# A change to a kernel

A Trainium2 kernel in raw Bass. Each change is traced through the code before it is run; then its result is given, and at the end why.

## The inputs

From the reference program:

~~~python
kernel_name = 'mk_lm_tower_d1_tok_ids1024_r4_716155'
~~~

The reference program's inputs, by name, type and shape:

~~~text
x: int32 [16, 128]
mask_BS_i1_0: int32 [16, 128]
L0_tok_word_emb: float32 [30522, 256]
L0_tok_pos_emb: float32 [128, 256]
L0_tok_type_emb: float32 [2, 256]
L0_tok_gamma: float32 [256]
L0_tok_beta: float32 [256]
L0_attn_Wk: float32 [256, 256]
L0_attn_Wq: float32 [256, 256]
L0_attn_Wv: float32 [256, 256]
L0_attn_Wo: float32 [256, 256]
L0_attn_bo: float32 [256]
L0_attn_kln_w: float32 [16]
L0_attn_kln_b: float32 [16]
L0_attn_qln_w: float32 [16]
L0_attn_qln_b: float32 [16]
L0_ffn_gate_w: float32 [8, 256]
L0_ffn_expert_bias: float32 [8]
L0_ffn_w1: float32 [8, 256, 704]
L0_ffn_w2: float32 [8, 704, 256]
L0_ffn_w3: float32 [8, 256, 704]
~~~

## The kernel

This version passes the check below. Parts that the changes do not touch are left out, as marked.

~~~python
from contextlib import ExitStack
import concourse.bass as bass
import concourse.mybir as mybir
P = 128
B = 16
D = 256
DK = D // P
H = 16
HD = D // H
HP = 32
GROUPS = H * HP // P
RG = P // HP
E = 8
F = 704
FH = F // 2
FK = -(-F // P)
FT = F - (FK - 1) * P
TOK = B * P
TOPK = 2
NT = (TOK * TOPK + E * (P - 1)) // P
NTP = NT + 2
RB = TOK // P
TROWS = E * RB + NTP - TOK * TOPK // P
NEG = -1.0e30
WARM_START, WARM_FIRST, WARM_EXPERTS = 32, 14, 12
QK_BANK, VY_BANK, T_BANK, O_BANK = 4, 5, 6, 7
GATE_AT, RANK_AT = 320, 288
def spread(ap, axis, count):
    ap = ap.unsqueeze(axis)
    shape = list(ap.shape)
    shape[axis] = count
    return ap.broadcast_to(shape)
def build_tower(nc, ids, types, word, rows, w_qkv, w_o, head_cols, gate_t, w1, w3, w2, out):
    f32, bf16, i32, u32 = mybir.dt.float32, mybir.dt.bfloat16, mybir.dt.int32, mybir.dt.uint32
    ALU, ACT, AX = mybir.AluOpType, mybir.ActivationFunctionType, mybir.AxisListType
    x2_dram = nc.dram_tensor("x2_rows", (TOK, D), f32).ap()
    table = nc.dram_tensor("slot_table", (TROWS * P, 2), f32).ap()
    ctx = ExitStack()
    with ctx:
        def sb(name, shape, dt=f32):
            return ctx.enter_context(nc.sbuf_tensor(name, shape, dt))
        def sem(name):
            return ctx.enter_context(nc.semaphore(name))
        w13_sb = sb("w13_sb", [P, E, DK, 2 * F])
        w2_sb = sb("w2_sb", [P, E, FK, D])
        h_all = sb("h_all", [P, B, D])
        wo_sb = sb("wo_sb", [P, DK, D])
        rows_sb = sb("rows_sb", [P, 6, D])
        ebias = sb("ebias", [P, E])
        gate_sb = sb("gate_sb", [P, DK, E])
        cols_sb = sb("cols_sb", [P, 4])
        ids_sb = sb("ids_sb", [P, B], i32)
        types_sb = sb("types_sb", [P, B], i32)
        typesf = sb("typesf", [P, B])
        ident = sb("ident", [P, P])
        identb = sb("identb", [P, P], bf16)
        upper = sb("upper", [P, P], bf16)
# ... lines 58 to 64 left out
        tcol = sb("tcol", [P, 1])
        zeros = sb("zeros", [P, TOPK])
        x_in = [sb(f"x_in{p}", [P, D]) for p in range(2)]
        x_base = sb("x_base", [P, D])
        tmp = sb("tmp", [P, D])
        st6 = sb("st6", [P, 3, 6])
        mv = sb("mv", [P, 3, 2])
        veps = sb("veps", [P, 3])
        rstd = sb("rstd", [P, 3])
        a_n = [sb(f"a_n{p}", [P, D]) for p in range(2)]
        aT = [sb(f"aT{p}", [P, DK, P]) for p in range(2)]
        v_aug = [sb(f"v_aug{p}", [P, H, HP]) for p in range(2)]
        o_raw = sb("o_raw", [P, GROUPS * P])
        ss = sb("ss", [P, 2 * H])
        sse = sb("sse", [P, 2 * H])
        rqk = sb("rqk", [P, 2 * H])
        qkn = sb("qkn", [P, 2 * H, HP])
        nmax = sb("nmax", [P, H])
        work = [sb(f"work{p}", [P, 4 * 512]) for p in range(2)]
        rden = sb("rden", [P, H])
        oT = sb("oT", [P, DK, P])
        x2 = [sb(f"x2_{p}", [P, D]) for p in range(2)]
        x2T = sb("x2T", [P, DK, P])
        gneg = sb("gneg", [P, 1])
        gexp = sb("gexp", [P, E])
        gsum = sb("gsum", [P, 1])
# ... lines 91 to 111 left out
        er = sb("er", [1, 2, NTP])
        er_i = sb("er_i", [1, NTP], i32)
        dest = sb("dest", [P, 2, NTP])
        dest_i = sb("dest_i", [P, NTP], i32)
        src_i = sb("src_i", [P, NTP], i32)
        slot_score = sb("slot_score", [P, NTP])
        src_c = [sb(f"src_c{p}", [P, 1], i32) for p in range(2)]
        dst_c = [sb(f"dst_c{p}", [P, 1], i32) for p in range(2)]
        PS = ctx.enter_context(nc.psum_tensor("PS", [P, 8, 512], f32))
        wqkv_sb = w2_sb[:, E - 1, :, :].rearrange("p k d -> p (k d)").rearrange("p (k n) -> p k n", k=DK)
        prep = o_raw[:, 0:2 * DK * H]
        late = w13_sb[:, E - 1, :, :].rearrange("p k n -> p (k n)")
        qT, kT = ([late[:, (2 * i + p) * 512:(2 * i + p + 1) * 512].rearrange("p (g s) -> p g s", s=P)
                   for p in range(2)] for i in range(2))
        sq = late[:, 2048:2560]
        o_n = rows_sb[:, 1, :]
        over = work[1][:, 0:E * RB].rearrange("p (e j) -> p e j", e=E)
        le8 = work[1][0:1, 128:128 + NTP * E].rearrange("p (t e) -> p t e", e=E)
        trow = work[1][0:NTP, 512:512 + 2 * P].rearrange("p (s c) -> p s c", c=2)
        pos_t0, type_diff = rows_sb[:, 0, :], rows_sb[:, 2, :]
        gamma, beta, bo = rows_sb[:, 3, :], rows_sb[:, 4, :], rows_sb[:, 5, :]
        probs, probsT = work[0], work[1]
        init_rows = work[0][:, 0:2 * P].rearrange("p (s c) -> p s c", c=2)
        zero_rows = work[1][:, 0:D]
        late_ranks, counts = PS[:, QK_BANK, 0:E], PS[:, QK_BANK, E:2 * E]
        def part(p, at, n):
            return work[p][:, at:at + n]
        XG, XT, HH, HT = 0, 256, 512, 512 + F
        hT_sb = [part(p, HT, FK * P).rearrange("p (k s) -> p k s", k=FK) for p in range(2)]
        h_sb = [part(p, HH, F) for p in range(2)]
        xg_sb = [part(p, XG, D) for p in range(2)]
        xT_sb = [part(p, XT, D).rearrange("p (k s) -> p k s", k=DK) for p in range(2)]
        y_sb = x_in
        ld_ids, ld_first, ld_small = sem("ld_ids"), sem("ld_first"), sem("ld_small")
        ld_qkv, ld_rest, ld_ffn = sem("ld_qkv"), sem("ld_rest"), sem("ld_ffn")
        pool_const, pool_step = sem("pool_const"), sem("pool_step")
        prep_done, prep_step = sem("prep_done"), sem("prep_step")
        table_init = sem("table_init")
        gathered = [sem(f"gathered{p}") for p in range(2)]
        pool_chain, dve_chain = sem("pool_chain"), sem("dve_chain")
        x_base_ready, x_summed, pool_bo = sem("x_base_ready"), sem("x_summed"), sem("pool_bo")
        var_e, var_a, var_f, var_qk = sem("var_e"), sem("var_a"), sem("var_f"), sem("var_qk")
        rstd_e, rstd_a, rstd_f, rstd_qk = sem("rstd_e"), sem("rstd_a"), sem("rstd_f"), sem("rstd_qk")
        x_used, a_ready = sem("x_used"), sem("a_ready")
        chosen_ready, slot_ready = sem("chosen_ready"), sem("slot_ready")
        aT_ps, aT_ready, qk_done, v_done, v_ready, sq_ready = (
            sem("aT_ps"), sem("aT_ready"), sem("qk_done"), sem("v_done"), sem("v_ready"), sem("sq_ready"))
        qkn_ready, q_ps, k_ps, q_ready, k_ready = (
            sem("qkn_ready"), sem("q_ps"), sem("k_ps"), sem("q_ready"), sem("k_ready"))
        s_done, max_done, exp_done = sem("s_done"), sem("max_done"), sem("exp_done")
        probsT_ps, probsT_ready, pv_done, o_ready = (
            sem("probsT_ps"), sem("probsT_ready"), sem("pv_done"), sem("o_ready"))
        o_raw_ready, o_back = sem("o_raw_ready"), sem("o_back")
        oT_ps, oT_ready, wo_done = sem("oT_ps"), sem("oT_ready"), sem("wo_done")
        x2_ready, x2T_ps, x2T_ready = sem("x2_ready"), sem("x2T_ps"), sem("x2T_ready")
        x2_stored = [sem(f"x2_stored{p}") for p in range(2)]
        gate_done, gneg_ready, gexp_ready = sem("gate_done"), sem("gneg_ready"), sem("gexp_ready")
        rank_done, sum_ready = sem("rank_done"), sem("sum_ready")
        scattered = [sem(f"scattered{p}") for p in range(2)]
        counts_done, rowi_ready, route_step, er_ready = (
            sem("counts_done"), sem("rowi_ready"), sem("route_step"), sem("er_ready"))
        trow_loaded, tab_tr, slots_ready, slots_read = (
            sem("trow_loaded"), sem("tab_tr"), sem("slots_ready"), sem("slots_read"))
        xg_loaded = [sem(f"xg_loaded{p}") for p in range(2)]
        xs_ready, xT_tr, xT_ready = sem("xs_ready"), sem("xT_tr"), sem("xT_ready")
        w13_done, silu_ready, hh_ready = sem("w13_done"), sem("silu_ready"), sem("hh_ready")
        hT_tr, hT_a_ready, hT_v_ready = sem("hT_tr"), sem("hT_a_ready"), sem("hT_v_ready")
        w2_done, y_ready = sem("w2_done"), sem("y_ready")
        y_stored = [sem(f"y_stored{p}") for p in range(2)]
        h_stored = sem("h_stored")
        block = ctx.enter_context(nc.Block())
        def wait(eng, s, n):
            if isinstance(n, int):
                n = min(n, B)
                if n <= 0:
                    return
            eng.wait_ge(s, n)
        def chain(eng, s):
            k = [0]
            def link(ins):
                k[0] += 1
                ins.then_inc(s, 1)
                eng.wait_ge(s, k[0])
            def clear():
                eng.sem_clear(s)
            return link, clear
        AHEAD, BEHIND = 4, 3
        LOOP = 4
        def valid(t):
            return not isinstance(t, int) or 0 <= t < B
        def half(j, p, ahead):
            return j + (p + ahead) // 2
        def attention(eng, step):
            for t in range(-AHEAD, LOOP):
                step(t, t % 2, t // 2)
            with eng.Fori(LOOP // 2, (B - AHEAD) // 2) as j:
                for p in range(2):
                    step(2 * j + p, p, j)
            for t in range(B - AHEAD, B + BEHIND):
                step(t, t % 2, t // 2)
        def experts(eng, first, loop_first, step):
            for t in range(first, loop_first):
                step(t, t % 2, (t - 1) // 2)
            with eng.Fori((loop_first - 1) // 2, (NT - 1) // 2) as j:
                for i in range(2):
                    step(2 * j + 1 + i, 1 - i, j)
        @block.sync
        def _(sp):
            sp.dma_start(ids_sb[:, :], ids).then_inc(ld_ids, 16)
            sp.dma_start(types_sb[:, :], types).then_inc(ld_first, 16)
            sp.dma_start(rows_sb[:, 0, :], rows[0:P, :]).then_inc(ld_first, 16)
            sp.dma_start(rows_sb[:, 1:3, :],
                         spread(rows[P:P + 2, :], 0, P)).then_inc(ld_first, 16)
            sp.dma_start(rows_sb[:, 3:6, :],
                         spread(rows[P + 2:P + 5, :], 0, P)).then_inc(ld_small, 16)
            sp.dma_start(ebias[:, :], spread(rows[P + 5, 0:E], 0, P)).then_inc(ld_small, 16)
            sp.dma_start(cols_sb[:, :], head_cols).then_inc(ld_small, 16)
            sp.wait_ge(pool_const, 1)
            sp.dma_start(table[0:P * P, :].rearrange("(r s) c -> r (s c)", s=P),
                         init_rows.rearrange("p s c -> p (s c)")).then_inc(table_init, 16)
            sp.dma_start(table[P * P:TROWS * P, :].rearrange("(r s) c -> r (s c)", s=P),
                         init_rows[0:TROWS - P].rearrange("p s c -> p (s c)")).then_inc(table_init, 16)
            sp.dma_start(out[TOK:TOK + P, :], zero_rows).then_inc(table_init, 16)
            expert_at = dict(zip((*range(LOOP), *range(B - AHEAD, B + BEHIND)), range(E - 1)))
            def load_expert(e):
                sp.dma_start(w13_sb[:, e, :, 0:F], w1[e].rearrange("(k p) n -> p k n", p=P)).then_inc(ld_ffn, 16)
                sp.dma_start(w13_sb[:, e, :, F:2 * F], w3[e].rearrange("(k p) n -> p k n", p=P)).then_inc(ld_ffn, 16)
                sp.dma_start(w2_sb[:, e, 0:FK - 1, :],
                             w2[e, 0:F - FT].rearrange("(k p) n -> p k n", p=P)).then_inc(ld_ffn, 16)
                sp.dma_start(w2_sb[0:FT, e, FK - 1, :], w2[e, F - FT:F]).then_inc(ld_ffn, 16)
            def step(t, p, j):
                u = t - 2
                if valid(u):
                    sp.wait_ge(x2_ready, u + 1)
                    sp.dma_start(x2_dram[bass.ds(u * P, P), :], x2[p][:, :]).then_inc(x2_stored[p], 16)
                    sp.dma_start(out[bass.ds(u * P, P), :],
                                 h_all[:, bass.ds(u, 1), :].rearrange("p o d -> p (o d)")).then_inc(h_stored, 16)
                if isinstance(t, int) and t in expert_at:
                    sp.wait_ge(x_summed, min(t + AHEAD, B))
                    load_expert(expert_at[t])
            attention(sp, step)
            sp.wait_ge(v_done, B)
            sp.wait_ge(var_qk, B)
            sp.wait_ge(s_done, RG * B)
            load_expert(E - 1)
        @block.gpsimd
        def _(pool):
            g = nc.gpsimd
            k = [0]
            def link(ins):
                k[0] += 1
                ins.then_inc(pool_step, 1)
                pool.wait_ge(pool_step, k[0])
# ... lines 265 to 269 left out
            def constants_1():
                link(g.memset(ident[:, :], 0.0))
                link(g.affine_select(out=ident[:, :], in_=ident[:, :], compare_op=ALU.not_equal, fill=1.0,
                                     base=0, pattern=[[-1, P]], channel_multiplier=1))
                g.tensor_copy(identb[:, :], ident[:, :])
                for p in range(2):
                    g.memset(v_aug[p][:, :, HD:HP], 1.0)
                g.memset(qkn[:, :, :], 0.0).then_inc(pool_const, 1)
            def constants_2():
                g.memset(mask[:, :], 0.0)
# ... lines 280 to 291 left out
                g.memset(chosen_sum[0][:, :], 0.0)
                g.memset(zeros[:, :], 0.0).then_inc(pool_const, 1)
            pool.wait_ge(ld_ids, 16)
            def gather(u, p, link):
                wait(pool, x_used, u - 1)
                link(g.tensor_copy(idx[p][:, :], ids_sb[:, bass.ds(u, 1)]))
                g.indirect_dma_start(x_in[p][:, :], None, word,
                                     bass.IndirectOffsetOnAxis(idx[p][:, :], 0)).then_inc(gathered[p], 16)
            def qk_power(u):
                pool.wait_ge(var_qk, u + 1)
                g.tensor_tensor(rqk[:, :], sse[:, :], neghalf[:, :], ALU.pow).then_inc(rstd_qk, 1)
# ... lines 303 to 354 left out
            g.indirect_dma_start(trow[:, :, :].rearrange("t s c -> t (s c)"), None,
                                 table.rearrange("(r s) c -> r (s c)", s=P),
                                 bass.IndirectOffsetOnAxis(rowi[0:NTP, :], 0)).then_inc(trow_loaded, 16)
            pool.wait_ge(slots_ready, 1)
            for p in range(2):
                pool.wait_ge(x2_stored[p], 16 * B // 2)
            pool.wait_ge(h_stored, 16 * B)
            def gather_tile(t, p, link):
                link(g.tensor_copy(src_c[p][:, :], src_i[:, bass.ds(t, 1)]))
                g.indirect_dma_start(xg_sb[p], None, x2_dram,
                                     bass.IndirectOffsetOnAxis(src_c[p][:, :], 0)).then_inc(xg_loaded[p], 16)
            def scatter(t, p, link):
                pool.wait_ge(y_ready, t + 1)
                link(g.tensor_copy(dst_c[p][:, :], dest_i[:, bass.ds(t, 1)]))
                g.indirect_dma_start(out, bass.IndirectOffsetOnAxis(dst_c[p][:, :], 0), y_sb[p][:, :],
                                     None, compute_op=ALU.add).then_inc(y_stored[p], 16)
            def step(t, p, j):
                link, clear = chain(pool, pool_chain)
                pool.wait_ge(xT_tr, t + 1)
                pool.wait_ge(xg_loaded[p], 16 * (j + 2 - p))
                gather_tile(t + 2, p, link)
                if not isinstance(t, int) or t > 2:
                    pool.wait_ge(y_stored[1 - p], 16 * j)
                if not isinstance(t, int) or t > 1:
                    pool.wait_ge(y_stored[p], 16 * (j + 1 - p))
                scatter(t - 1, 1 - p, link)
                clear()
# ... lines 382 to 395 left out
        def _(act):
# ... lines 397 to 401 left out
            def exponentials(t, banks):
                for r in banks:
                    act.wait_ge(max_done, RG * t + r + 1)
                    for g in range(GROUPS):
                        c = r * GROUPS + g
                        last = a.activation(probs[:, c * P:(c + 1) * P], PS[:, r, g * P:(g + 1) * P], ACT.Exp,
                                            bias=nmax[:, c:c + 1])
                    last.then_inc(exp_done, 1)
            def transposed(t, banks):
                for r in banks:
                    act.wait_ge(probsT_ps, RG * t + r + 1)
                    a.activation(probsT[:, r * 512:(r + 1) * 512], PS[:, r, :], ACT.Copy).then_inc(probsT_ready, 1)
            def step(t, p, j):
                def outputs_out(u):
                    act.wait_ge(pv_done, u + 1)
                    wait(act, o_back, u)
                    a.activation(o_raw[:, :], PS[:, O_BANK, :], ACT.Copy).then_inc(o_raw_ready, 1)
                def x2_out(u):
                    act.wait_ge(x2T_ps, u + 1)
                    wait(act, gate_done, u)
                    a.activation(x2T[:, :, :].rearrange("p k s -> p (k s)"), PS[:, T_BANK, 0:D],
                                 ACT.Copy).then_inc(x2T_ready, 1)
                def gate_exponentials(u):
                    act.wait_ge(gneg_ready, u + 1)
                    a.activation(gexp[:, :], PS[:, T_BANK, GATE_AT:GATE_AT + E], ACT.Exp, bias=gneg[:, :],
                                 accum_out=gsum[:, :]).then_inc(gexp_ready, 1)
                def normalized_out(u):
                    act.wait_ge(oT_ps, u + 1)
                    wait(act, wo_done, u)
                    a.activation(oT[:, :, :].rearrange("p k s -> p (k s)"), PS[:, O_BANK, 0:D],
                                 ACT.Copy).then_inc(oT_ready, 1)
                if isinstance(t, int) and t >= B:
                    if t == B:
# ... lines 435 to 468 left out
                if valid(u):
                    act.wait_ge(v_done, u + 1)
                    wait(act, pv_done, u - 1)
                    a.activation(v_aug[1 - p][:, :, 0:HD], PS[:, VY_BANK, 0:D].rearrange("p (h s) -> p h s", s=HD),
                                 ACT.Copy).then_inc(v_ready, 1)
                if valid(t - 2):
                    gate_exponentials(t - 2)
# ... lines 476 to 480 left out
                if valid(u):
                    act.wait_ge(aT_ps, u + 1)
                    wait(act, v_done, u - 1)
                    a.activation(aT[1 - p][:, :, :].rearrange("p k s -> p (k s)"), PS[:, O_BANK, 0:D],
                                 ACT.Copy).then_inc(aT_ready, 1)
            act.wait_ge(pool_const, 1)
            a.activation(gneg[:, :], neghalf[:, 0:1], ACT.Exp)
            act.wait_ge(pool_const, 2)
            act.wait_ge(ld_small, 48)
            act.wait_ge(table_init, 48)
            act.wait_ge(prep_done, 2)
            attention(act, step)
            def x_out(t, p):
                act.wait_ge(xT_tr, t + 1)
                a.activation(xT_sb[p].rearrange("p k s -> p (k s)"), PS[:, T_BANK, 0:D], ACT.Copy).then_inc(xT_ready, 1)
            def silu(t, p):
                act.wait_ge(w13_done, t + 1)
                a.activation(h_sb[p].rearrange("p (c n) -> p c n", c=2), PS[:, 0:2, 0:FH],
                             ACT.Silu).then_inc(silu_ready, 1)
            def h_out(t, p):
                act.wait_ge(hT_tr, t + 1)
                a.activation(hT_sb[p][:, 0:4, :].rearrange("p k s -> p (k s)"), PS[:, 4, :],
                             ACT.Copy).then_inc(hT_a_ready, 1)
            def expert_step(t, p, j):
                silu(t, p)
                x_out(t + 1, 1 - p)
                h_out(t, p)
            x_out(0, 0)
            expert_step(0, 0, 0)
            experts(act, 1, 1, expert_step)
        @block.vector
        def _(dve):
            v = nc.vector
            k = [0]
            def plink(ins):
                k[0] += 1
                ins.then_inc(prep_step, 1)
                dve.wait_ge(prep_step, k[0])
# ... lines 519 to 522 left out
            def scale_queries():
                dve.wait_ge(ld_small, 48)
                v.tensor_scalar(cols_sb[:, 0:2], cols_sb[:, 0:2], HD ** -0.5, None,
                                ALU.mult).then_inc(prep_done, 1)
            def center_weights():
                dve.wait_ge(ld_qkv, 16)
                for kk in range(DK):
                    wqk = wqkv_sb[:, kk, 0:2 * D].rearrange("p (h s) -> p h s", s=HD)
                    mean = prep[:, kk * 2 * H:(kk + 1) * 2 * H]
                    plink(v.tensor_reduce(mean, wqk, axis=AX.X, op=ALU.add))
                    plink(v.tensor_scalar(mean, mean, -1.0 / HD, None, ALU.mult))
                    v.tensor_tensor(wqk, wqk, spread(mean, 2, HD),
                                    ALU.add).then_inc(prep_done, 1)
            def stats(link, src, c, eps, var):
                link(v.bn_stats(st6[:, c, :], src))
                link(v.bn_aggr(mv[:, c, :], st6[:, c, :]))
                v.tensor_scalar(veps[:, c:c + 1], mv[:, c, 1:2], eps, None, ALU.add).then_inc(var, 1)
            def normalize(dst, src, c):
                return v.tensor_scalar(dst, src, mv[:, c, 0:1], rstd[:, c:c + 1], ALU.subtract, ALU.mult)
            def qk_variance(u, link):
                dve.wait_ge(sq_ready, u + 1)
                link(v.tensor_reduce(ss[:, :], sq[:, :].rearrange("p (h s) -> p h s", s=HD), axis=AX.X,
                                     op=ALU.add))
                v.tensor_scalar(sse[:, :], ss[:, :], 1.0 / HD, 1e-5, ALU.mult, ALU.add).then_inc(var_qk, 1)
            def row(u):
                return h_all[:, bass.ds(u, 1), :].rearrange("p o d -> p (o d)")
            def step(t, p, j):
# ... lines 550 to 554 left out
                def maxima(banks):
                    for r in banks:
                        dve.wait_ge(s_done, RG * t + r + 1)
                        v.tensor_reduce(nmax[:, RG * r:RG * r + RG], PS[:, r, :].rearrange("p (g s) -> p g s", s=P),
                                        axis=AX.X, op=ALU.max, negate=True).then_inc(max_done, 1)
                def add_attention(u):
                    dve.wait_ge(wo_done, u + 1)
                    dve.wait_ge(pool_bo, u + 1)
                    link(v.tensor_tensor(row(u), row(u), PS[:, VY_BANK, D:2 * D], ALU.add))
                    stats(link, row(u), 2, 1e-5, var_f)
                def ffn_input(u, p, j):
                    dve.wait_ge(rstd_f, u + 1)
                    wait(dve, x2T_ps, u - 1)
                    if not isinstance(u, int) or u >= 2:
                        dve.wait_ge(x2_stored[p], 16 * half(j, p, -2))
                    normalize(x2[p][:, :], row(u), 2).then_inc(x2_ready, 1)
                def divide(u):
                    dve.wait_ge(o_back, u + 1)
                    wait(dve, oT_ps, u)
                    po = PS[:, O_BANK, :].rearrange("p (h w) -> p h w", w=HP)
                    link(v.reciprocal(rden[:, :], po[:, :, HD]))
                    v.tensor_tensor(o_n[:, :].rearrange("p (h s) -> p h s", s=HD), po[:, :, 0:HD],
                                    spread(rden[:, :], 2, HD),
                                    ALU.mult).then_inc(o_ready, 1)
                def gate_maximum(u):
                    dve.wait_ge(gate_done, u + 1)
                    v.tensor_reduce(gneg[:, :], PS[:, T_BANK, GATE_AT:GATE_AT + E], axis=AX.X, op=ALU.max,
                                    negate=True).then_inc(gneg_ready, 1)
# ... lines 583 to 600 left out
                def slots(u):
# ... lines 602 to 609 left out
                    for c in range(TOPK):
                        last = v.scalar_tensor_tensor(junk[:, c, :], iota_e[:, :], topf[:, c:c + 1], ranked[:, :],
                                                      ALU.is_equal, ALU.mult, accum_out=slotf[q][:, c:c + 1])
                    last.then_inc(slot_ready, 1)
                if isinstance(t, int) and t >= B:
                    if t == B:
# ... lines 616 to 634 left out
                if valid(u):
                    dve.wait_ge(rstd_qk, u + 1)
                    wait(dve, k_ps, u)
                    v.tensor_tensor(qkn[:, :, 0:HD], PS[:, QK_BANK, :].rearrange("p (h s) -> p h s", s=HD),
                                    spread(rqk[:, :], 2, HD),
                                    ALU.mult).then_inc(qkn_ready, 1)
                if valid(t):
                    maxima((2, 3))
# ... lines 643 to 682 left out
            def link(ins):
                k[0] += 1
                ins.then_inc(route_step, 1)
                dve.wait_ge(route_step, k[0])
# ... lines 687 to 694 left out
            link(v.tensor_scalar(ended[:, 0, :], ends, tile_no[:, :], 0.0, ALU.is_le, ALU.add,
                                 accum_out=erow[:, 0:1]))
            link(v.tensor_tensor(ended[:, 1, :], ended[:, 0, :], ntile[:, 0, :], ALU.mult))
            link(v.tensor_reduce(erow[:, 1:2], ended[:, 1, :], axis=AX.X, op=ALU.add))
            link(v.tensor_tensor(erow[:, 2:3], tile_no[:, :], erow[:, 1:2], ALU.subtract))
            link(v.scalar_tensor_tensor(erow[:, 3:4], erow[:, 0:1], float(RB), erow[:, 2:3], ALU.mult, ALU.add))
            v.tensor_copy(rowi[:, :], erow[:, 3:4]).then_inc(rowi_ready, 1)
            link(v.tensor_tensor(le8[:, :, :], spread(ntile[0:1, 3, :], 1, NTP),
                                 spread(tile_row[:, :], 2, E), ALU.is_le))
            link(v.tensor_reduce(er[:, 0, :], le8[:, :, :], axis=AX.X, op=ALU.add))
            link(v.tensor_scalar(er[:, 1, :], er[:, 0, :], float(E - 1), None, ALU.min))
            v.tensor_copy(er_i[:, :], er[:, 1, :]).then_inc(er_ready, 1)
            dve.wait_ge(tab_tr, 1)
            rows_to = PS[:, T_BANK, 0:NTP]
            link(v.tensor_scalar(dest[:, 1, :], rows_to, float(TOK), float(TOK), ALU.is_ge, ALU.mult))
            link(v.tensor_tensor(dest[:, 0, :], rows_to, dest[:, 1, :], ALU.subtract))
            v.tensor_copy(src_i[:, :], dest[:, 0, :]).then_inc(slots_ready, 1)
            v.tensor_copy(dest_i[:, :], rows_to)
            v.tensor_copy(slot_score[:, :], PS[:, T_BANK, P:P + NTP]).then_inc(slots_read, 1)
            dve.wait_ge(slots_read, 1)
            def scale(t, p, n):
                dve.wait_ge(xg_loaded[p], 16 * n)
                v.tensor_scalar(xg_sb[p], xg_sb[p], slot_score[:, bass.ds(t, 1)], None, ALU.mult).then_inc(xs_ready, 1)
            def times(t, p):
                dve.wait_ge(silu_ready, t + 1)
                hp = h_sb[p].rearrange("p (c n) -> p c n", c=2)
                v.tensor_tensor(hp, hp, PS[:, 2:4, 0:FH], ALU.mult).then_inc(hh_ready, 1)
            def h_out(t, p):
                dve.wait_ge(hT_tr, t + 1)
                v.tensor_copy(hT_sb[p][:, 4, :], PS[:, 5, 0:P])
                v.tensor_copy(hT_sb[p][0:FT, 5, :], PS[0:FT, 5, P:2 * P]).then_inc(hT_v_ready, 1)
            def y_out(t, p, stored):
                dve.wait_ge(w2_done, t + 1)
                if stored is not None:
                    dve.wait_ge(y_stored[p], 16 * stored)
                v.tensor_copy(y_sb[p][:, :], PS[:, 7, 0:D]).then_inc(y_ready, 1)
            def expert_step(t, p, j):
                scale(t + 1, 1 - p, j + 2)
                times(t, p)
                y_out(t - 1, 1 - p, None if isinstance(t, int) and t <= 2 else j)
                h_out(t, p)
            scale(0, 0, 1)
            scale(1, 1, 1)
            times(0, 0)
            h_out(0, 0)
            experts(dve, 1, 3, expert_step)
            y_out(NT - 1, 0, NT // 2)
        @block.tensor
        def _(pe):
            n = nc.tensor
            def transposes(src, count, width=P, rows=P, bank=T_BANK, at=0):
                for i in range(count):
                    last = n.transpose(PS[0:width, bank, at + i * rows:at + (i + 1) * rows],
                                       src[:, i * width:(i + 1) * width], ident[0:rows, 0:rows])
                return last
            def keep_warm(count):
                for _ in range(count):
                    n.matmul(PS[:, 0, :], identb[:, :], spread(identb[:, :], 1, GROUPS), start=True, stop=True)
            def values(u, p, heads):
                for h in heads:
                    r, g = h % RG, h // RG
                    at = (r * GROUPS + g) * P
                    last = n.matmul(PS[HP * r:HP * r + HP, O_BANK, g * P:(g + 1) * P], v_aug[p][:, h, :],
                                    probsT[:, at:at + P], start=True, stop=True)
                return last
            def step(t, p, j):
                edge = isinstance(t, int)
                def scores(banks):
                    for r in banks:
                        if not edge or t > 0:
                            pe.wait_ge(probsT_ready, RG * (t - 1) + r + 1)
                        n.matmul(PS[:, r, :], identb[:, :],
                                 spread(mask[:, :], 1, GROUPS),
                                 start=True, stop=True)
                    pe.wait_ge(q_ready, t + 1)
                    pe.wait_ge(k_ready, t + 1)
                    for g in range(GROUPS):
                        for r in banks:
# ... lines 773 to 775 left out
                            if g == GROUPS - 1:
                                last.then_inc(s_done, 1)
                def keys_to_rows(banks):
                    for r in banks:
                        pe.wait_ge(exp_done, RG * t + r + 1)
                        transposes(probs[:, r * 512:(r + 1) * 512], GROUPS, bank=r).then_inc(probsT_ps, 1)
                def project(u, p, bank, w0, w, done):
                    for k in range(DK):
                        last = n.matmul(PS[:, bank, 0:w], aT[p][:, k, :], wqkv_sb[:, k, w0:w0 + w],
                                        start=(k == 0), stop=(k == DK - 1))
                    last.then_inc(done, 1)
                def keys_and_queries_to_rows(u):
                    pe.wait_ge(qkn_ready, u + 1)
                    flat = qkn[:, :, :].rearrange("p h s -> p (h s)")
                    wait(pe, gexp_ready, t - 2)
                    wait(pe, slot_ready, t - 3)
                    transposes(flat[:, 0:H * HP], GROUPS).then_inc(q_ps, 1)
                    transposes(flat[:, H * HP:2 * H * HP], GROUPS, bank=QK_BANK).then_inc(k_ps, 1)
                def output_projection(u):
                    pe.wait_ge(oT_ready, u + 1)
                    wait(pe, var_f, u)
                    wait(pe, v_ready, u + 3)
                    for k in range(DK):
                        last = n.matmul(PS[:, VY_BANK, D:2 * D], oT[:, k, :], wo_sb[:, k, :],
                                        start=(k == 0), stop=(k == DK - 1))
                    last.then_inc(wo_done, 1)
                def outputs(u):
                    pe.wait_ge(probsT_ready, RG * u + RG)
                    pe.wait_ge(v_ready, u + 1)
                    wait(pe, aT_ready, u + 4)
                    wait(pe, oT_ready, u)
                    values(u, 1 - p, range(H)).then_inc(pv_done, 1)
                def outputs_back(u):
                    pe.wait_ge(o_raw_ready, u + 1)
                    transposes(o_raw, GROUPS, bank=O_BANK).then_inc(o_back, 1)
                def outputs_to_rows(u):
                    pe.wait_ge(o_ready, u + 1)
                    transposes(o_n, DK, bank=O_BANK).then_inc(oT_ps, 1)
                def x2_to_rows(u):
                    wait(pe, q_ready, u + 4)
                    if edge:
                        wait(pe, gexp_ready, u)
                        wait(pe, slot_ready, u - 1)
                    pe.wait_ge(x2_ready, u + 1)
                    transposes(x2[u % 2 if edge else p], DK).then_inc(x2T_ps, 1)
                def gate(u):
                    pe.wait_ge(x2T_ready, u + 1)
                    for k in range(DK):
                        last = n.matmul(PS[:, T_BANK, GATE_AT:GATE_AT + E], x2T[:, k, :], gate_sb[:, k, :],
                                        start=(k == 0), stop=(k == DK - 1))
                    last.then_inc(gate_done, 1)
                def rank(u):
                    pe.wait_ge(chosen_ready, u + 1)
# ... lines 829 to 898 left out
                if valid(u):
                    pe.wait_ge(a_ready, u + 1)
                    wait(pe, oT_ready, t)
                    wait(pe, aT_ready, u)
                    transposes(a_n[1 - p], DK, bank=O_BANK).then_inc(aT_ps, 1)
            pe.wait_ge(pool_const, 2)
            keep_warm(WARM_START)
            pe.wait_ge(prep_done, 2 + DK)
            attention(pe, step)
            pe.wait_ge(sum_ready, B)
            pe.wait_ge(slot_ready, B)
            n.matmul(counts, onesb[:, :], chosen_sum[0][:, :],
                     start=True, stop=True).then_inc(counts_done, 1)
            pe.wait_ge(trow_loaded, 16)
            for c in range(2):
                last = n.transpose(PS[:, T_BANK, c * P:c * P + NTP], trow[:, :, c], ident[0:NTP, 0:NTP])
            last.then_inc(tab_tr, 1)
            keep_warm(WARM_EXPERTS)
            pe.wait_ge(er_ready, 1)
            pe.wait_ge(slots_read, 1)
            pe.wait_ge(ld_ffn, 16 * 4 * E)
            def x_in_t(t, p):
                pe.wait_ge(xs_ready, t + 1)
                if not isinstance(t, int) or t > 0:
                    pe.wait_ge(xT_ready, t)
                transposes(xg_sb[p], DK).then_inc(xT_tr, 1)
            def up(t, p, e):
                pe.wait_ge(xT_ready, t + 1)
                if not isinstance(t, int) or t > 0:
                    pe.wait_ge(silu_ready, t)
                    pe.wait_ge(hh_ready, t)
                for c in range(4):
                    for k in range(DK):
                        last = n.matmul(PS[:, c, 0:FH], xT_sb[p][:, k, :],
                                        w13_sb[:, bass.ds(e, 1), k, c * FH:(c + 1) * FH],
                                        start=(k == 0), stop=(k == DK - 1))
                last.then_inc(w13_done, 1)
            def h_t(t, p):
                pe.wait_ge(hh_ready, t + 1)
                if not isinstance(t, int) or t > 0:
                    pe.wait_ge(hT_a_ready, t)
                    pe.wait_ge(hT_v_ready, t)
                for i in range(FK):
                    w = min(P, F - i * P)
                    last = n.transpose(PS[0:w, 4 + i // 4, i % 4 * P:(i % 4 + 1) * P],
                                       h_sb[p][:, i * P:i * P + w], ident[:, :])
                last.then_inc(hT_tr, 1)
            def down(t, p, e):
                pe.wait_ge(hT_a_ready, t + 1)
                pe.wait_ge(hT_v_ready, t + 1)
                if not isinstance(t, int) or t > 0:
                    pe.wait_ge(y_ready, t)
                for i in range(FK):
                    w = min(P, F - i * P)
                    last = n.matmul(PS[:, 7, 0:D], hT_sb[p][0:w, i, :], w2_sb[0:w, bass.ds(e, 1), i, :],
                                    start=(i == 0), stop=(i == FK - 1))
                last.then_inc(w2_done, 1)
            def expert_of(t):
                return pe.value_load(er_i[0:1, bass.ds(t, 1)], min_val=0, max_val=E - 1)
            def expert_step(t, p, j):
                up(t, p, expert_of(t))
                x_in_t(t + 1, 1 - p)
                down(t - 1, 1 - p, expert_of(t - 1))
                h_t(t, p)
            x_in_t(0, 0)
            up(0, 0, expert_of(0))
            x_in_t(1, 1)
            h_t(0, 0)
            experts(pe, 1, 3, expert_step)
            down(NT - 1, 0, expert_of(NT - 1))
def kernel(**inputs):
    import concourse.bacc as bacc
    import numpy as np
    from concourse.bass_utils import run_bass_kernel_spmd
    a = {name: np.asarray(v) for name, v in inputs.items()}
    def padded(v):
        return np.tile(np.concatenate([v, np.zeros(HP - HD, v.dtype)]), RG)
    bias_row = np.zeros(D, np.float32)
    bias_row[0:E] = a["L0_ffn_expert_bias"]
    arrays = {
        "ids": np.ascontiguousarray(a["x"].T),
        "types": np.ascontiguousarray(a["mask_BS_i1_0"].T),
        "word": a["L0_tok_word_emb"],
        "rows": np.concatenate([a["L0_tok_pos_emb"], a["L0_tok_type_emb"], a["L0_tok_gamma"][None],
                                a["L0_tok_beta"][None], a["L0_attn_bo"][None], bias_row[None]]),
        "w_qkv": np.concatenate([a["L0_attn_Wq"], a["L0_attn_Wk"], a["L0_attn_Wv"]], axis=1),
        "w_o": a["L0_attn_Wo"],
        "head_cols": np.stack([padded(a[f"L0_attn_{n}"]) for n in ("qln_w", "qln_b", "kln_w", "kln_b")], axis=1),
        "gate_t": np.ascontiguousarray(a["L0_ffn_gate_w"].T),
        "w1": a["L0_ffn_w1"],
        "w3": a["L0_ffn_w3"],
        "w2": a["L0_ffn_w2"],
    }
    arrays = {name: np.ascontiguousarray(v) for name, v in arrays.items()}
    nc = bacc.Bacc("TRN2", target_bir_lowering=False, num_devices=1)
    args = [nc.dram_tensor(f"{name}_dram", v.shape, mybir.dt.from_np(v.dtype), kind="ExternalInput").ap()
            for name, v in arrays.items()]
    out = nc.dram_tensor("out_dram", (TOK + P, D), mybir.dt.float32, kind="ExternalOutput").ap()
    build_tower(nc, *args, out)
    r = run_bass_kernel_spmd(nc, [{f"{name}_dram": v for name, v in arrays.items()}], core_ids=[0])
    return r.results[0]["out_dram"][0:TOK].reshape(B, P, D)
~~~

## The check

Each version is built for the chip and then run in the instruction-level simulator with its race detector on. The run must end, and the outputs must be finite and agree with the reference within bounds. A version can fail by a data race, a semaphore race, a deadlock, NaN or inf, wrong values, a read of memory that it has not written, or a refusal by the build. The simulator fills memory that was never written with NaN and refuses most reads of bytes that still belong to an earlier tile.

## Change 1, to the kernel above

~~~diff
--- before.py
+++ after.py
@@ -43,7 +43,7 @@
             return ctx.enter_context(nc.semaphore(name))
         w13_sb = sb("w13_sb", [P, E, DK, 2 * F])
         w2_sb = sb("w2_sb", [P, E, FK, D])
-        h_all = sb("h_all", [P, B, D])
+        arena = sb("arena", [P, B * D + 2 * H * HP + GROUPS * P])
         wo_sb = sb("wo_sb", [P, DK, D])
         rows_sb = sb("rows_sb", [P, 6, D])
         ebias = sb("ebias", [P, E])
@@ -74,11 +74,9 @@
         a_n = [sb(f"a_n{p}", [P, D]) for p in range(2)]
         aT = [sb(f"aT{p}", [P, DK, P]) for p in range(2)]
         v_aug = [sb(f"v_aug{p}", [P, H, HP]) for p in range(2)]
-        o_raw = sb("o_raw", [P, GROUPS * P])
         ss = sb("ss", [P, 2 * H])
         sse = sb("sse", [P, 2 * H])
         rqk = sb("rqk", [P, 2 * H])
-        qkn = sb("qkn", [P, 2 * H, HP])
         nmax = sb("nmax", [P, H])
         work = [sb(f"work{p}", [P, 4 * 512]) for p in range(2)]
         rden = sb("rden", [P, H])
@@ -118,6 +116,10 @@
         src_c = [sb(f"src_c{p}", [P, 1], i32) for p in range(2)]
         dst_c = [sb(f"dst_c{p}", [P, 1], i32) for p in range(2)]
         PS = ctx.enter_context(nc.psum_tensor("PS", [P, 8, 512], f32))
+        h_all = arena[:, 0:B * D].rearrange("p (b d) -> p b d", d=D)
+        qkn = arena[:, B * D:B * D + 2 * H * HP].rearrange("p (h s) -> p h s", s=HP)
+        o_raw = arena[:, B * D + 2 * H * HP:B * D + 2 * H * HP + GROUPS * P]
+        ws = [arena[:, p * DK * 2 * F:(p + 1) * DK * 2 * F].rearrange("p (k n) -> p k n", k=DK) for p in range(2)]
         wqkv_sb = w2_sb[:, E - 1, :, :].rearrange("p k d -> p (k d)").rearrange("p (k n) -> p k n", k=DK)
         prep = o_raw[:, 0:2 * DK * H]
         late = w13_sb[:, E - 1, :, :].rearrange("p k n -> p (k n)")
@@ -136,12 +138,13 @@
         late_ranks, counts = PS[:, QK_BANK, 0:E], PS[:, QK_BANK, E:2 * E]
         def part(p, at, n):
             return work[p][:, at:at + n]
-        XG, XT, HH, HT = 0, 256, 512, 512 + F
+        XG, XT, HH, HT = 0, 256, 512, 512 + FK * P
         hT_sb = [part(p, HT, FK * P).rearrange("p (k s) -> p k s", k=FK) for p in range(2)]
-        h_sb = [part(p, HH, F) for p in range(2)]
+        s_sb = [part(p, HH, FK * P).rearrange("p (k s) -> p k s", k=FK) for p in range(2)]
         xg_sb = [part(p, XG, D) for p in range(2)]
         xT_sb = [part(p, XT, D).rearrange("p (k s) -> p k s", k=DK) for p in range(2)]
         y_sb = x_in
+        up_ps = [PS[:, 3 * p:3 * p + 3, :].rearrange("p b (i c s) -> p (b i) c s", c=2, s=P) for p in range(2)]
         ld_ids, ld_first, ld_small = sem("ld_ids"), sem("ld_first"), sem("ld_small")
         ld_qkv, ld_rest, ld_ffn = sem("ld_qkv"), sem("ld_rest"), sem("ld_ffn")
         pool_const, pool_step = sem("pool_const"), sem("pool_step")
@@ -174,8 +177,8 @@
             sem("trow_loaded"), sem("tab_tr"), sem("slots_ready"), sem("slots_read"))
         xg_loaded = [sem(f"xg_loaded{p}") for p in range(2)]
         xs_ready, xT_tr, xT_ready = sem("xs_ready"), sem("xT_tr"), sem("xT_ready")
+        w_a_ready, w_v_ready, pads_ready = sem("w_a_ready"), sem("w_v_ready"), sem("pads_ready")
         w13_done, silu_ready, hh_ready = sem("w13_done"), sem("silu_ready"), sem("hh_ready")
-        hT_tr, hT_a_ready, hT_v_ready = sem("hT_tr"), sem("hT_a_ready"), sem("hT_v_ready")
         w2_done, y_ready = sem("w2_done"), sem("y_ready")
         y_stored = [sem(f"y_stored{p}") for p in range(2)]
         h_stored = sem("h_stored")
@@ -235,7 +238,9 @@
             expert_at = dict(zip((*range(LOOP), *range(B - AHEAD, B + BEHIND)), range(E - 1)))
             def load_expert(e):
                 sp.dma_start(w13_sb[:, e, :, 0:F], w1[e].rearrange("(k p) n -> p k n", p=P)).then_inc(ld_ffn, 16)
-                sp.dma_start(w13_sb[:, e, :, F:2 * F], w3[e].rearrange("(k p) n -> p k n", p=P)).then_inc(ld_ffn, 16)
+                w3e = w3[e].rearrange("(k p) n -> p k n", p=P)
+                sp.dma_start(w13_sb[:, e, :, F + FT:2 * F], w3e[:, :, 0:F - FT]).then_inc(ld_ffn, 16)
+                sp.dma_start(w13_sb[:, e, :, F:F + FT], w3e[:, :, F - FT:F]).then_inc(ld_ffn, 16)
                 sp.dma_start(w2_sb[:, e, 0:FK - 1, :],
                              w2[e, 0:F - FT].rearrange("(k p) n -> p k n", p=P)).then_inc(ld_ffn, 16)
                 sp.dma_start(w2_sb[0:FT, e, FK - 1, :], w2[e, F - FT:F]).then_inc(ld_ffn, 16)
@@ -490,21 +495,29 @@
             act.wait_ge(table_init, 48)
             act.wait_ge(prep_done, 2)
             attention(act, step)
+            def weights_in(t, p):
+                e = act.value_load(er_i[0:1, bass.ds(t, 1)], min_val=0, max_val=E - 1)
+                if not isinstance(t, int) or t >= 2:
+                    act.wait_ge(w13_done, t - 1)
+                a.activation(ws[p][:, 0:1, :], w13_sb[:, bass.ds(e, 1), 0, :], ACT.Copy).then_inc(w_a_ready, 1)
             def x_out(t, p):
                 act.wait_ge(xT_tr, t + 1)
                 a.activation(xT_sb[p].rearrange("p k s -> p (k s)"), PS[:, T_BANK, 0:D], ACT.Copy).then_inc(xT_ready, 1)
             def silu(t, p):
                 act.wait_ge(w13_done, t + 1)
-                a.activation(h_sb[p].rearrange("p (c n) -> p c n", c=2), PS[:, 0:2, 0:FH],
-                             ACT.Silu).then_inc(silu_ready, 1)
-            def h_out(t, p):
-                act.wait_ge(hT_tr, t + 1)
-                a.activation(hT_sb[p][:, 0:4, :].rearrange("p k s -> p (k s)"), PS[:, 4, :],
-                             ACT.Copy).then_inc(hT_a_ready, 1)
+                if not isinstance(t, int) or t >= 2:
+                    act.wait_ge(hh_ready, t - 1)
+                a.activation(s_sb[p], up_ps[p][:, :, 0, :], ACT.Silu).then_inc(silu_ready, 1)
             def expert_step(t, p, j):
+                weights_in(t + 1, 1 - p)
                 silu(t, p)
                 x_out(t + 1, 1 - p)
-                h_out(t, p)
+            act.wait_ge(h_stored, 16 * B)
+            act.wait_ge(k_ps, B)
+            act.wait_ge(o_back, B)
+            act.wait_ge(ld_ffn, 16 * 5 * E)
+            act.wait_ge(er_ready, 1)
+            weights_in(0, 0)
             x_out(0, 0)
             expert_step(0, 0, 0)
             experts(act, 1, 1, expert_step)
@@ -704,6 +717,18 @@
             link(v.tensor_reduce(er[:, 0, :], le8[:, :, :], axis=AX.X, op=ALU.add))
             link(v.tensor_scalar(er[:, 1, :], er[:, 0, :], float(E - 1), None, ALU.min))
             v.tensor_copy(er_i[:, :], er[:, 1, :]).then_inc(er_ready, 1)
+            v.memset(w2_sb[FT:P, :, FK - 1, :], 0.0)
+            for p in range(2):
+                v.memset(hT_sb[p][FT:P, FK - 1, :], 0.0).then_inc(pads_ready, 1)
+            def weights_in(t, p):
+                e = dve.value_load(er_i[0:1, bass.ds(t, 1)], min_val=0, max_val=E - 1)
+                if not isinstance(t, int) or t >= 2:
+                    dve.wait_ge(w13_done, t - 1)
+                v.tensor_copy(ws[p][:, 1:2, :], w13_sb[:, bass.ds(e, 1), 1, :]).then_inc(w_v_ready, 1)
+            dve.wait_ge(h_stored, 16 * B)
+            dve.wait_ge(ld_ffn, 16 * 5 * E)
+            dve.wait_ge(er_ready, 1)
+            weights_in(0, 0)
             dve.wait_ge(tab_tr, 1)
             rows_to = PS[:, T_BANK, 0:NTP]
             link(v.tensor_scalar(dest[:, 1, :], rows_to, float(TOK), float(TOK), ALU.is_ge, ALU.mult))
@@ -717,26 +742,25 @@
                 v.tensor_scalar(xg_sb[p], xg_sb[p], slot_score[:, bass.ds(t, 1)], None, ALU.mult).then_inc(xs_ready, 1)
             def times(t, p):
                 dve.wait_ge(silu_ready, t + 1)
-                hp = h_sb[p].rearrange("p (c n) -> p c n", c=2)
-                v.tensor_tensor(hp, hp, PS[:, 2:4, 0:FH], ALU.mult).then_inc(hh_ready, 1)
-            def h_out(t, p):
-                dve.wait_ge(hT_tr, t + 1)
-                v.tensor_copy(hT_sb[p][:, 4, :], PS[:, 5, 0:P])
-                v.tensor_copy(hT_sb[p][0:FT, 5, :], PS[0:FT, 5, P:2 * P]).then_inc(hT_v_ready, 1)
+                if not isinstance(t, int) or t >= 2:
+                    dve.wait_ge(w2_done, t - 1)
+                v.tensor_tensor(hT_sb[p][:, 0:FK - 1, :], s_sb[p][:, 0:FK - 1, :], up_ps[p][:, 0:FK - 1, 1, :], ALU.mult)
+                v.tensor_tensor(hT_sb[p][0:FT, FK - 1, :], s_sb[p][0:FT, FK - 1, :], up_ps[p][FT:P, FK - 1, 0, :],
+                                ALU.mult).then_inc(hh_ready, 1)
             def y_out(t, p, stored):
                 dve.wait_ge(w2_done, t + 1)
                 if stored is not None:
                     dve.wait_ge(y_stored[p], 16 * stored)
                 v.tensor_copy(y_sb[p][:, :], PS[:, 7, 0:D]).then_inc(y_ready, 1)
             def expert_step(t, p, j):
+                weights_in(t + 1, 1 - p)
                 scale(t + 1, 1 - p, j + 2)
                 times(t, p)
                 y_out(t - 1, 1 - p, None if isinstance(t, int) and t <= 2 else j)
-                h_out(t, p)
             scale(0, 0, 1)
+            weights_in(1, 1)
             scale(1, 1, 1)
             times(0, 0)
-            h_out(0, 0)
             experts(dve, 1, 3, expert_step)
             y_out(NT - 1, 0, NT // 2)
         @block.tensor
@@ -916,54 +940,42 @@
             keep_warm(WARM_EXPERTS)
             pe.wait_ge(er_ready, 1)
             pe.wait_ge(slots_read, 1)
-            pe.wait_ge(ld_ffn, 16 * 4 * E)
+            pe.wait_ge(ld_ffn, 16 * 5 * E)
+            pe.wait_ge(pads_ready, 2)
             def x_in_t(t, p):
                 pe.wait_ge(xs_ready, t + 1)
                 if not isinstance(t, int) or t > 0:
                     pe.wait_ge(xT_ready, t)
                 transposes(xg_sb[p], DK).then_inc(xT_tr, 1)
-            def up(t, p, e):
+            def up(t, p):
                 pe.wait_ge(xT_ready, t + 1)
-                if not isinstance(t, int) or t > 0:
-                    pe.wait_ge(silu_ready, t)
-                    pe.wait_ge(hh_ready, t)
-                for c in range(4):
-                    for k in range(DK):
-                        last = n.matmul(PS[:, c, 0:FH], xT_sb[p][:, k, :],
-                                        w13_sb[:, bass.ds(e, 1), k, c * FH:(c + 1) * FH],
-                                        start=(k == 0), stop=(k == DK - 1))
+                pe.wait_ge(w_a_ready, t + 1)
+                pe.wait_ge(w_v_ready, t + 1)
+                if not isinstance(t, int) or t >= 2:
+                    pe.wait_ge(hh_ready, t - 1)
+                for i in range(FK):
+                    for c, at in enumerate((i * P, F + FT + i * P) if i < FK - 1 else (i * P,)):
+                        for k in range(DK):
+                            last = n.matmul(up_ps[p][:, i, c, :], ws[p][:, k, at:at + P], xT_sb[p][:, k, :],
+                                            start=(k == 0), stop=(k == DK - 1))
                 last.then_inc(w13_done, 1)
-            def h_t(t, p):
+            def down(t, p, e):
                 pe.wait_ge(hh_ready, t + 1)
-                if not isinstance(t, int) or t > 0:
-                    pe.wait_ge(hT_a_ready, t)
-                    pe.wait_ge(hT_v_ready, t)
-                for i in range(FK):
-                    w = min(P, F - i * P)
-                    last = n.transpose(PS[0:w, 4 + i // 4, i % 4 * P:(i % 4 + 1) * P],
-                                       h_sb[p][:, i * P:i * P + w], ident[:, :])
-                last.then_inc(hT_tr, 1)
-            def down(t, p, e):
-                pe.wait_ge(hT_a_ready, t + 1)
-                pe.wait_ge(hT_v_ready, t + 1)
                 if not isinstance(t, int) or t > 0:
                     pe.wait_ge(y_ready, t)
                 for i in range(FK):
-                    w = min(P, F - i * P)
-                    last = n.matmul(PS[:, 7, 0:D], hT_sb[p][0:w, i, :], w2_sb[0:w, bass.ds(e, 1), i, :],
+                    last = n.matmul(PS[:, 7, 0:D], hT_sb[p][:, i, :], w2_sb[:, bass.ds(e, 1), i, :],
                                     start=(i == 0), stop=(i == FK - 1))
                 last.then_inc(w2_done, 1)
             def expert_of(t):
                 return pe.value_load(er_i[0:1, bass.ds(t, 1)], min_val=0, max_val=E - 1)
             def expert_step(t, p, j):
-                up(t, p, expert_of(t))
+                up(t, p)
                 x_in_t(t + 1, 1 - p)
                 down(t - 1, 1 - p, expert_of(t - 1))
-                h_t(t, p)
             x_in_t(0, 0)
-            up(0, 0, expert_of(0))
+            up(0, 0)
             x_in_t(1, 1)
-            h_t(0, 0)
             experts(pe, 1, 3, expert_step)
             down(NT - 1, 0, expert_of(NT - 1))
 def kernel(**inputs):
~~~

### Trace

1. Diff in order.
- `h_all`, `qkn`, `o_raw` become views of `arena`; `ws[0..1]` are laid over all of it.
- `HT` moves to 512+FK*P; `s_sb` replaces `h_sb`; `up_ps[p]` takes banks 3p..3p+2.
- Semaphores `w_a_ready`, `w_v_ready`, `pads_ready` replace `hT_tr`, `hT_a_ready`, `hT_v_ready`.
- `load_expert` issues five DMAs, with the w3 tail placed first.
- ACT gets `weights_in`, new waits, a new `silu`, and loses `h_out`.
- DVE gets pad memsets, `weights_in`, a new `times`, and loses `h_out`.
- PE: `up` swaps its operands, `h_t` goes, `down` uses 128 rows.

2. Sizes. F=704, FK=6, FT=64, NT=39, NTP=41. Arena is 4096+1024+512 = 5632 floats; `ws` needs 2*2*1408 = 5632, an exact fit. The arena equals the removed tensors, so space does not grow. Three semaphores leave and three come. In `work`: `s_sb` 512..1280, `hT_sb` 1280..2048, ending at the tile's end.

3. Is the weight layout consistent? w13 row: w1 in 0..704, w3[640:704] in 704..768, w3[0:640] in 768..1408. In `up`, i=0..4 with c=1 uses at=768+128i, up to 1280..1408, which is w3 chunk i. For i=5, at=640..768 is w1's tail, then w3's tail. So output partitions 0..63 hold gate values and 64..127 hold w3 values. `times` multiplies `s_sb[p][0:FT, 5]` by `up_ps[p][FT:P, 5, 0]`, the matching rows. The DMA widths are 640 and 64 on both sides. Values agree.

4. Orientation: lhsT is `ws[p][:, k, at:at+P]` (D by ff), rhs is `xT_sb` (D by token), so the product is ff by token. That is the stationary operand `down` needs, with w2 as rhs. Each bank of `up_ps` holds (i,c) = 2x2 blocks of 128; merging b (step 512) and i (step 256, count 2) is uniform. Each k-group closes before the next start in the bank. The PSUM page of the Trainium skill says that start clears bits, not data, so finished groups survive. Block (5, c=1) is unwritten, but `silu` reads c=0 only and `times` reads c=1 for 0..4 only.

5. Do the rows 64..127 of chunk 5 hold real bytes? `v.memset(w2_sb[FT:P, :, FK - 1, :], 0.0)` and both `hT_sb` pad memsets precede `pads_ready` = 2, and PE waits for 2. `times` later writes only 0:FT there, so the zeros last. The w2 tail DMA writes partitions 0:64, and the other w2 DMA writes chunks 0..4, so neither meets the memset. Expert 7's chunk 5 aliases `wqkv_sb` columns 1280..1536; DVE has by then waited `wo_done` for the last block, behind every projection on PE. The TensorE page has matmuls complete in program order. The `hT_sb` pads lie over `probs`/`probsT` columns 1920..2048, whose PE readers precede `wo_done` too. `trow` (512..768) and `le8` (128..456) are elsewhere.

6. First overwrite of the arena. ACT writes 0..1408 and 2816..4224; DVE writes 1408..2816 and 4224..5632. h_all's last readers are the out DMAs and DVE normalize; SP issues a store after `x2_ready` u+1, and `h_stored` 256 = 16 stores at 16 is the full count, awaited by both writers. `qkn` at 4096..4224 on ACT: `k_ps` B covers both transposes. DVE over `qkn`: its printed wait reaches only k_ps 15. Is the last transpose open? `wo_done` 16 comes later on the same PE queue, and `add_attention` waits for it. `o_raw`: `divide` waits `o_back` 16, which follows ACT's write through `o_raw_ready`. The pool's bias use of rows is ahead of `pool_bo`. Closed.

7. Loaded weights. Eight experts times five DMAs times 16 = 640 = `16 * 5 * E`, on ACT, DVE and PE. SP's last load depends on `v_done`, `var_qk`, `s_done`, all attention, so DVE's new wait before `tab_tr` cannot hold its own supplier. `er_i` is read by ACT and DVE after `er_ready`. `weights_in` reaches index 39, inside 41 columns, clamped to 7.

8. Loop protocol for ws. `weights_in(t)` waits w13_done ≥ t-1, meaning up(t-2) is complete. t=2: ≥1. t=20: ≥19. t=39: ≥38, and the total reaches 39. `up(t)` waits both ready counts ≥ t+1. ACT's loop runs 1..38; DVE and PE have static 1, 2 and then 3..38 with j=1..18. Odd t has p=1 everywhere. ACT at t=1 in the loop asks hh_ready ≥ 0, trivially met.

9. Loop protocol for `up_ps`, `s_sb`, `hT_sb`. up(t) waits hh_ready ≥ t-1, so times(t-2) is done, and it followed silu(t-2). silu(t) waits the same count for `s_sb`. times(t) waits w2_done ≥ t-1, so down(t-2) is done. down(t-1) waits hh_ready ≥ t. xT: x_out(t+1) follows silu(t), whose wait w13_done ≥ t+1 covers up(t-1). Nothing uses the removed hT semaphores in the printed lines.

10. Cycle test at t. PE runs up(t), x_in_t(t+1), down(t-1). DVE runs weights_in(t+1) needing up(t-1), scale(t+1), times(t) needing silu(t) and down(t-2), then y_out(t-1) needing down(t-1). ACT runs weights_in(t+1), silu(t), x_out(t+1). Every need points to earlier work or to an independent predecessor. down(t-1) needs times(t-1) and y_out(t-2), both in DVE's previous step. At the start, PE x_in_t(0) needs only scale(0); up(0) needs weights_in(0) on both engines. At the end, down(38) and y_out(38) match. No cycle.

11. Bank conflicts. Tile parities use banks 0..2 and 3..5; T_BANK is 6 and y is 7. silu(t+1) and times(t) touch opposite sets. up(1) rewrites banks 4 and 5 after w_a_ready, which follows all of ACT's attention reads, and after DVE's `slots_read`, which follows its reads of counts. Clear.

12. Legality. `times` tail has an SBUF input at partition 0, a PSUM input at 64 and output at 0. The VectorE page compares only SBUF starts and allows one PSUM tensor input. Memsets start at 64 with 64 partitions. ACT Silu source [P,6,128] matches the destination; the ws copies are [P,1,1408] on both sides. Value loads on ACT and DVE have the shape of PE's; the Trainium skill does not say more. choose, rank and slots are partly left out; the verdict does not use them.

13. Weighing: no fault found. The riskiest new access is the overlay of `ws` on live attention buffers, closed by `h_stored` 256, `k_ps`/`o_back` B on ACT and `wo_done` on DVE. The remainder of risk is the cross-partition operand and the register reads on the new engines. The forecast is a pass.

Verdict before the run: it passes the check (chance of passing: 82 in 100).

### Result

The version passed the check. It also gave the right result on a Trainium2 chip.

## Why change 1 passed

A near version failed with a data race:

~~~text
RaceCondition: Single-core race (core 0)
WRITE(zeros) without proper synchronization with prior op READ(zeros) which is Pool instruction #248, but this WRITE is only synchronized with Pool instructions through #243.
Prior Instruction I-593 :  PL TensorTensor wait:S[slot_ready]>=16 out=[dt.float32@slotf1_set:[[2, 128], [1, 2]]] in=[dt.float32@slotf1_set:[[2, 128], [1, 2]], dt.float32@zeros_set:[[2, 128], [1, 2]]] op=AluOpType.add  update:S[pool_chain]++1
Current Instruction I-2468 : DVE Memset out=[dt.float32@zeros_set:[[2, 128], [1, 2]]] mode=Const constant=0  update:S[pads_ready]++1
~~~

From that version to this one:

~~~diff
--- before.py
+++ after.py
@@ -720,6 +720,5 @@
             v.memset(w2_sb[FT:P, :, FK - 1, :], 0.0)
             for p in range(2):
-                v.memset(hT_sb[p][FT:P, FK - 1, :], 0.0)
-            v.memset(zeros[:, :], 0.0).then_inc(pads_ready, 1)
+                v.memset(hT_sb[p][FT:P, FK - 1, :], 0.0).then_inc(pads_ready, 1)
             def weights_in(t, p):
                 e = dve.value_load(er_i[0:1, bass.ds(t, 1)], min_val=0, max_val=E - 1)
@@ -943,5 +942,5 @@
             pe.wait_ge(slots_read, 1)
             pe.wait_ge(ld_ffn, 16 * 5 * E)
-            pe.wait_ge(pads_ready, 1)
+            pe.wait_ge(pads_ready, 2)
             def x_in_t(t, p):
                 pe.wait_ge(xs_ready, t + 1)
~~~

The easiest place to break is the set of new DVE writes placed after `er_ready`, while Pool may still be working on the last routing blocks. In this version those writes go to `w2_sb[FT:P, :, FK - 1, :]` and `hT_sb[p][FT:P, FK - 1, :]`. The earlier users of those bytes are the V weights and `probs`/`probsT`, whose PE readers come before the last `wo_done` that DVE has awaited. `pads_ready` reaches 2 through the two `hT_sb` memsets, and `pe.wait_ge(pads_ready, 2)` holds `down` until both are done. The `w2_sb` memset stands before them on DVE's queue, which a skill page calls strict FIFO.

The near version also had `v.memset(zeros[:, :], 0.0).then_inc(pads_ready, 1)`. Its message names DVE I-2468 writing `zeros` against Pool I-593 (#248), a TensorTensor that reads `zeros` after `S[slot_ready]>=16`. DVE was ordered only with Pool through #243. `slot_ready` runs from DVE to Pool, so it does not show DVE that the read has ended. With the memset gone, the DVE code shown leaves `zeros` alone and its increment moves to the `hT_sb` memsets.

The deciding rule is the message's: a write needs a wait that covers the other engine's last read. The near version's extra memset writes 0 over 0 in `zeros`; that version was not shown run on a chip.

The trace in hindsight. The forecast was right. Steps 5 and 6 decided it: they name the last readers of the pad bytes and of the arena, and the waits that cover them.

The limit of one PSUM tensor input in step 12 stands on the PSUM page. Recounted: arena 5632, `HT` 1280 with pad columns 1920..2048, `ld_ffn` 640, `h_stored` 256, last `weights_in` index 39 against `w13_done` 38.

Step 6's remark on Pool's bias use, step 11's on the reads of `counts`, and step 5's placement of DVE's `wo_done` wait rest partly on left-out lines. The pass settles for the checker, and the chip run for the result, step 12's doubts on the cross-partition `times` operands and the register loads on ACT and DVE.

To carry over. When a change adds a DVE memset of a buffer that Pool also reads, find a wait by which DVE learns that Pool's last read is complete; a semaphore that DVE itself raises for Pool does not give it, even when the value written is unchanged.
